# A change to a kernel

A Trainium2 kernel in raw Bass. Each change is traced through the code before it is run; then its result is given, and at the end why.

## The inputs

From the reference program:

~~~python
kernel_name = 'mk_cond_resid_d1_seqx_r2_14ba42'
~~~

The reference program's inputs, by name, type and shape:

~~~text
x: float32 [16, 512, 512]
cond_64: float32 [16, 64]
mask_BxS_bf1: bool [16, 512]
L0_cond_g_norm: float32 [512]
L0_cond_Wq: float32 [512, 1024]
L0_cond_Wkv: float32 [512, 128]
L0_cond_q_scale: float32 [64]
L0_cond_k_scale: float32 [64]
L0_cond_null_attn_bias: float32 [16]
L0_cond_w0: float32 [1, 512]
L0_cond_b0: float32 [512]
L0_cond_g0: float32 [512]
L0_cond_w1: float32 [512, 512]
L0_cond_b1: float32 [512]
L0_cond_g1: float32 [512]
L0_cond_w2: float32 [512, 16]
L0_cond_b2: float32 [16]
L0_cond_Wout: float32 [1024, 512]
L0_cond_g_out: float32 [512]
~~~

## The kernel

This version passes the check below. Parts that the changes do not touch are left out, as marked.

~~~python
import concourse.bass as bass
from concourse import mybir
from contextlib import ExitStack
def cond_attention_kernel(nc, x, cond, mask, g_norm, wq, wkv, q_scale, k_scale, null_bias,
                          w0, b0, g0, w1, b1, g1, w2, b2, wout, g_out, table_dram, out):
    f32, f32r, u8 = mybir.dt.float32, mybir.dt.float32r, mybir.dt.uint8
    ALU = mybir.AluOpType
    ACT = mybir.ActivationFunctionType
    AX = mybir.AxisListType
    P = 128
    B, S, D = x.shape
    NT = S // P
    TILES = B * NT
    DC = D // P
    DH = q_scale.shape[0]
    H = null_bias.shape[0]
    INNER = H * DH
    PAIRS = H // 2
    HALF = INNER // 2
    KVN = 2 * DH + H
    QUAD = 4
# ... lines 22 to 37 stand in the diff
    with ctx:
        def sb(name, shape, dt=f32):
            return ctx.enter_context(nc.sbuf_tensor(name, shape, dt))
        def sem(name):
            return ctx.enter_context(nc.semaphore(name))
        wq_h, wq_l = sb("wq_h", [P, DC, INNER], f32r), sb("wq_l", [P, DC, INNER], f32r)
        wk_h, wk_l = sb("wk_h", [P, DC, KVN], f32r), sb("wk_l", [P, DC, KVN], f32r)
        wo_h, wo_l = sb("wo_h", [P, PAIRS, D], f32r), sb("wo_l", [P, PAIRS, D], f32r)
        bias = sb("bias", [P, H, S])
        null_w = sb("null_w", [96, D], f32r)
        ident, flip = sb("ident", [P, P]), sb("flip", [P, P])
        g_out_b = sb("g_out_b", [P, D])
        qk_scale = sb("qk_scale", [P, DH])
        neg_null_bias = sb("neg_null_bias", [P, H])
        neg_half = sb("neg_half", [P, H + 1])
        x_in = sb("x_in", [P, 4, D])
        x_norm = sb("x_norm", [P, D])
        xT_h, xT_l = sb("xT_h", [P, DC, P], f32r), sb("xT_l", [P, DC, P], f32r)
        kv = sb("kv", [P, 2, KVN])
        q_raw = sb("q_raw", [P, INNER])
        k_squares = sb("k_squares", [P, DH])
        norm2 = sb("norm2", [P, 2, H + 1])
        norm2c = sb("norm2c", [P, 2, H + 1])
        rnorm = sb("rnorm", [P, 2, H + 1])
        q_norm = sb("q_norm", [P, H // 2, 2, DH])
        k_norm = sb("k_norm", [P, 2, DH])
# ... lines 64 to 70 stand in the diff
        neg_max, sums, null_e = sb("neg_max", [P, 2, H]), sb("sums", [P, 2, H]), sb("null_e", [P, 2, H])
        null_d, den, rden = sb("null_d", [P, 2, H]), sb("den", [P, 2, H]), sb("rden", [P, 2, H])
        null_p = sb("null_p", [P, 2, 3, 32])
        null_pT = sb("null_pT", [96, P], f32r)
        oT_h, oT_l = sb("oT_h", [P, PAIRS, P], f32r), sb("oT_l", [P, PAIRS, P], f32r)
        y = sb("y", [P, 2, D])
        x_st, x_mv, x_ve, x_rs = sb("x_st", [P, 6]), sb("x_mv", [P, 2]), sb("x_ve", [P, 1]), sb("x_rs", [P, 1])
        o_st, o_mv, o_ve, o_rs = sb("o_st", [P, 6]), sb("o_mv", [P, 2]), sb("o_ve", [P, 1]), sb("o_rs", [P, 1])
        g_norm_c, b2_c, v_null = sb("g_norm_c", [P, DC]), sb("b2_c", [H, 1]), sb("v_null", [P, 1])
        w2_sb, pos = sb("w2_sb", [P, DC, H]), sb("pos", [P, NT])
        s_st, s_mv, s_ve, s_rs = sb("s_st", [P, NT, 6]), sb("s_mv", [P, NT, 2]), sb("s_ve", [P, NT]), sb("s_rs", [P, NT])
        psum = [ctx.enter_context(nc.psum_tensor(f"bank{i}", [P, 512], f32)) for i in range(8)]
        score_bank, pT_bank, o_bank, m0, m1 = psum[0:SR], psum[SR:SR + 2], psum[5], psum[6], psum[7]
        x_loaded = [sem(f"x_loaded{i}") for i in range(4)]
        y_stored = [sem(f"y_stored{i}") for i in range(2)]
        mask_loaded = sem("mask_loaded")
        xT_made, kv_made, qT_made = sem("xT_made"), sem("kv_made"), sem("qT_made")
        kT_made, null_pT_made, out_made = sem("kT_made"), sem("null_pT_made"), sem("out_made")
# ... lines 89 to 101 stand in the diff
        x_rs_done, rnorm_done, null_s_done, neg_null_s_done = sem("x_rs_done"), sem("rnorm_done"), sem("null_s_done"), sem("neg_null_s_done")
        scaled, null_p_done, v_copied, o_rs_done = sem("scaled"), sem("null_p_done"), sem("v_copied"), sem("o_rs_done")
        passed = sem("passed")
        null_pT_hi = sem("null_pT_hi")
        dma_wq, dma_wout, dma_wkv, dma_small, dma_mlp = sem("dma_wq"), sem("dma_wout"), sem("dma_wkv"), sem("dma_small"), sem("dma_mlp")
        table_stored, table_back = sem("table_stored"), [sem(f"table_back{i}") for i in range(4)]
        zeroed, table_tail, ident_made, pos_made = sem("zeroed"), sem("table_tail"), sem("ident_made"), sem("pos_made")
        k_null_ve, k_null_rs, v_null_placed = sem("k_null_ve"), sem("k_null_rs"), sem("v_null_placed")
        mlp_link, mlp_ve, mlp_rs, mlp_affine = sem("mlp_link"), sem("mlp_ve"), sem("mlp_rs"), sem("mlp_affine")
        mlp_tanh, mlp_silu, hT_made, hT_ready, h2_made = sem("mlp_tanh"), sem("mlp_silu"), sem("hT_made"), sem("hT_ready"), sem("h2_made")
        wqh_made, wkh_made, woh_made, wk_null = sem("wqh_made"), sem("wkh_made"), sem("woh_made"), sem("wk_null")
        dve_staged = sem("dve_staged")
        null_w_made, null_w_ready = sem("null_w_made"), sem("null_w_ready")
        null_w_hi, null_w_lo = sem("null_w_hi"), sem("null_w_lo")
        table_made, table_ready = sem("table_made"), sem("table_ready")
        flipped, bias_even, bias_odd = sem("flipped"), sem("bias_even"), sem("bias_odd")
# ... lines 118 to 131 left out
        def need(eng, semaphore, value):
            if not isinstance(value, int) or value > 0:
                eng.wait_ge(semaphore, value)
        def need_apart(eng, semaphore, value):
            need(eng, semaphore, value)
            if not isinstance(value, int):
                eng.sem_inc(passed, 1)
        def tile_of(b, j):
            return b * NT + j
        def real(b, j, offset=0):
            return not isinstance(b, int) or 0 <= b * NT + j + offset < TILES
        def where(b, j, offset):
            return b + (j + offset) // NT, (j + offset) % NT
# ... lines 145 to 151 left out
                        step(b, j, h)
            for t in range((B - 1) * NT, B * NT + 1):
                for h in range(H):
                    step(t // NT, t % NT, h)
        def ring_before(s, ring):
            return s - ring if s >= ring else max(o for o in range(NT * H) if o % ring == s % ring) - NT * H
        def head_at(b, j, h, lag):
# ... lines 159 to 164 stand in the diff
        def _(sp):
            def bcast(ap, n=P):
                return ap.partition_broadcast(n)
            sp.dma_start(g_norm_c[:], g_norm.rearrange("(c p) -> p c", p=P), allow_slow_non_contiguous=True).then_inc(dma_small, 16)
            sp.dma_start(k_null, bcast(cond[0, :])).then_inc(dma_small, 16)
            sp.dma_start(qk_tmp[:, 0, :], bcast(q_scale)).then_inc(dma_small, 16)
            sp.dma_start(qk_tmp[:, 1, :], bcast(k_scale)).then_inc(dma_small, 16)
            for i in range(2):
                sp.dma_start(v_null[i * DH:(i + 1) * DH, :], cond[1, :].rearrange("(p a) -> p a", a=1)).then_inc(dma_small, 16)
            sp.dma_start(neg_null_bias[:], bcast(null_bias)).then_inc(dma_small, 16)
            sp.dma_start(b2_c[:], b2.rearrange("(p a) -> p a", a=1)).then_inc(dma_small, 16)
            sp.dma_start(g_out_b[:], bcast(g_out)).then_inc(dma_small, 16)
            for place, w in ((mlp_w0, w0[0, :]), (mlp_b[0], b0), (mlp_g[0], g0), (mlp_b[1], b1), (mlp_g[1], g1)):
                sp.dma_start(place, bcast(w)).then_inc(dma_mlp, 16)
            sp.dma_start(mlp_w1, w1.rearrange("(c p) n -> p c n", p=P)).then_inc(dma_mlp, 16)
            sp.dma_start(w2_sb[:], w2.rearrange("(c p) n -> p c n", p=P)).then_inc(dma_mlp, 16)
            sp.dma_start(wq_stage, wq.rearrange("(c p) n -> p c n", p=P)).then_inc(dma_wq, 16)
            sp.dma_start(wkv_f[:, :, 0:2 * DH], wkv.rearrange("(c p) n -> p c n", p=P)).then_inc(dma_wkv, 16)
            sp.dma_start(wout_stage, wout.rearrange("(c p) n -> p c n", p=P)).then_inc(dma_wout, 16)
            sp.dma_start(x_in[:, 0, :], x_v[0, 0]).then_inc(x_loaded[0], 16)
            sp.wait_ge(table_ready, 1)
            sp.wait_ge(table_tail, 1)
            sp.dma_start(table_dram, table).then_inc(table_stored, 16)
            sp.wait_ge(table_stored, 16)
            sp.wait_ge(dve_staged, 3)
            sp.wait_ge(wqh_made, DC)
            sp.wait_ge(woh_made, 1)
            sp.wait_ge(null_w_made, 1)
            for i in range(4):
                hs = H // 4
                src = bass.AP(table_dram.tensor, i * hs * TW, [[1, P], [TW, hs], [1, S]])
                sp.dma_start(probs[:, i * hs:(i + 1) * hs, :], src).then_inc(table_back[i], 16)
            def step(b, j, h):
                if h == 0 and real(b, j, 3):
# ... lines 199 to 206 stand in the diff
                    need_apart(sp, y_done, tile_of(bb, jj) + 1)
                    sp.dma_start(out_v[bb, jj], y[:, jj % 2, :]).then_inc(y_stored[jj % 2], 16)
            run(sp, step)
            for i in range(2):
                sp.wait_ge(y_stored[i], 16 * TILES // 2)
        @block.tensor
        def _(pe):
            pe.wait_ge(v_null_placed, 1)
            pe.wait_ge(dma_wout, 16)
            for p in range(PAIRS):
                last = nc.tensor.matmul(psum[7][0:H, :], v_null_sel[:, p, :], wout_stage[:, p, :], start=(p == 0), stop=(p == PAIRS - 1))
            last.then_inc(null_w_made, 1)
            pe.wait_ge(ident_made, 2)
            pe.wait_ge(dma_mlp, 7 * 16)
            for layer in range(2):
# ... lines 222 to 224 left out
                for c in range(DC):
                    for t in range(NT):
                        last = nc.tensor.transpose(psum[4 * layer + c][:, t * P:(t + 1) * P], mlp_h[:, t, c * P:(c + 1) * P], ident[:])
                    last.then_inc(hT_made, 1)
                pe.wait_ge(hT_ready, DC * (layer + 1))
                if layer == 0:
                    for t in range(NT):
                        for c in range(DC):
                            last = nc.tensor.matmul(psum[t][:], hT[:, c, t * P:(t + 1) * P], mlp_w1[:, c, :], start=(c == 0), stop=(c == DC - 1))
                        last.then_inc(h2_made, 1)
            for c in range(DC):
                last = nc.tensor.matmul(psum[0][0:H, :], w2_sb[:, c, :], hT[:, c, :], start=(c == 0), stop=(c == DC - 1))
# ... lines 237 to 249 left out
            def three(dst, a_h, a_l, b_h, b_l, first, last):
                nc.tensor.matmul(dst, a_h, b_h, start=first, stop=False)
                nc.tensor.matmul(dst, a_h, b_l, start=False, stop=False)
                return nc.tensor.matmul(dst, a_l, b_h, start=False, stop=last)
            def piece(b, j, h):
                up, (ub, uj) = real(b, j, 1), where(b, j, 1)
                U = tile_of(ub, uj)
                down, (ob, oj) = real(b, j, -1), where(b, j, -1)
                O = tile_of(ob, oj)
                if h == X_AT and up:
                    need(pe, x_norm_done, U + 1)
                    need(pe, z_done, U - 2)
                    for c in range(DC):
                        last = nc.tensor.transpose(m1[:, c * P:(c + 1) * P], x_norm[:, c * P:(c + 1) * P], ident[:])
                    last.then_inc(xT_made, 1)
                if h == KV_AT and up:
                    need(pe, xTl_ready, U + 1)
# ... lines 267 to 313 stand in the diff
                if there:
                    s = tile_of(bb, jj) * H + hh
                    need(pe, scaled, tile_of(bb, jj) * PAIRS + hh // 2 + 1)
                    need(pe, pT_odd if hh % 2 else pT_even, tile_of(bb, jj) * PAIRS + hh // 2)
                    for k in range(jj + 1):
# ... lines 319 to 337 stand in the diff
                if real(b, j):
# ... lines 339 to 352 stand in the diff
            for t in range(NT):
                act.wait_ge(mlp_affine, t + 1)
                if t == 3:
                    act.wait_ge(mlp_silu, 1)
                nc.scalar.activation(tanh[t % 3], mlp_h[:, t, :], ACT.Tanh, scale=0.5).then_inc(mlp_tanh, 1)
            act.wait_ge(dma_wq, 16)
            act.wait_ge(dma_small, 9 * 16)
            for c in range(DC):
                nc.scalar.activation(wq_h[:, c, :], wq_stage[:, c, :], ACT.Copy, scale=g_norm_c[:, c:c + 1]).then_inc(wqh_made, 1)
            for layer in range(2):
                for c in range(DC):
# ... lines 364 to 366 left out
                    nc.scalar.activation(hT[:, c, :], psum[4 * layer + c][:], ACT.Copy, scale=0.5).then_inc(hT_ready, 1)
                if layer == 0:
                    act.wait_ge(dma_wout, 16)
                    nc.scalar.activation(wo_h[:].rearrange("p c n -> p (c n)"), wout_stage.rearrange("p c n -> p (c n)"), ACT.Copy).then_inc(woh_made, 1)
                    act.wait_ge(null_w_made, 1)
                    act.wait_ge(zeroed, 6)
                    for i in range(2):
                        nc.scalar.activation(null_w[32 * i:32 * i + H, :], psum[7][0:H, :], ACT.Copy).then_inc(null_w_hi, 1)
# ... lines 375 to 377 left out
                    nc.scalar.activation(null_w[64:64 + H, :], null_w_tmp, ACT.Copy).then_inc(null_w_ready, 1)
                    for c in range(DC):
                        nc.scalar.activation(wk_h[:, c, :], wkv_f[:, c, :], ACT.Copy, scale=g_norm_c[:, c:c + 1]).then_inc(wkh_made, 1)
# ... lines 381 to 383 left out
                        nc.scalar.activation(tanh[(t + 1) % 3], mlp_h[:, t, :], ACT.Tanh, scale=0.5).then_inc(mlp_tanh, 1)
            for h in range(0, H, 2):
                act.wait_ge(flipped, h + 1)
                nc.scalar.activation(bias[:, h, :], psum[h % 8][:], ACT.Copy).then_inc(bias_even, 1)
            def step(b, j, h):
                bb, jj, hh, there = head_at(b, j, h, LAG_T)
# ... lines 390 to 445 stand in the diff
                    nc.scalar.activation(probs[:, h, 0:n], probs[:, h, 0:n], ACT.Exp, bias=neg_max[:, j % 2, h:h + 1],
                                         scale=-1.0, accum_out=sums[:, j % 2, h:h + 1]).then_inc(exp_done, 1)
                    if h % QUAD == QUAD - 1:
                        q = slice(h - QUAD + 1, h + 1)
                        need(act, null_d_done, T * QUAD + h // QUAD + 1)
                        nc.scalar.activation(null_e[:, j % 2, q], null_d[:, j % 2, q], ACT.Exp).then_inc(null_e_done, 1)
            run(act, step)
        @block.vector
        def _(dve):
# ... lines 455 to 492 left out
            for c in range(DC):
# ... lines 494 to 499 left out
                last = nc.vector.scalar_tensor_tensor(wq_l[:, c, :], wq_stage[:, c, :], g_norm_c[:, c:c + 1], wq_h[:, c, :], ALU.mult, ALU.subtract)
            last.then_inc(dve_staged, 1)
            dve.wait_ge(null_w_hi, 2)
            lo_half(nc.vector, null_w_tmp, psum[7][0:H, :], null_w[0:H, :]).then_inc(null_w_lo, 1)
# ... lines 504 to 508 left out
            lo_half(nc.vector, wo_l[:].rearrange("p c n -> p (c n)"), wout_stage.rearrange("p c n -> p (c n)"),
                    wo_h[:].rearrange("p c n -> p (c n)")).then_inc(dve_staged, 1)
            dve.wait_ge(table_made, 1)
            nc.vector.memset(table[:, S:TW], MASKED).then_inc(table_tail, 1)
            nc.vector.tensor_scalar(table[:, 0:S], psum[0][0:H, :], b2_c[:], None, ALU.add).then_inc(table_ready, 1)
            dve.wait_ge(wkh_made, DC)
            for c in range(DC):
                last = nc.vector.scalar_tensor_tensor(wk_l[:, c, :], wkv_f[:, c, :], g_norm_c[:, c:c + 1], wk_h[:, c, :], ALU.mult, ALU.subtract)
            last.then_inc(dve_staged, 1)
            for h in range(1, H, 2):
                dve.wait_ge(flipped, h + 1)
                nc.vector.tensor_copy(bias[:, h, :], psum[h % 8][:]).then_inc(bias_odd, 1)
            def step(b, j, h):
                bb, jj, hh, there = head_at(b, j, h, LAG_T)
# ... lines 523 to 529 stand in the diff
                U = tile_of(ub, uj)
# ... lines 531 to 546 stand in the diff
                if up and h == KV_AT + 5:
                    need(dve, k_rnorm_done, U + 1)
                    need(dve, kT_made, U)
                    need(dve, kv_copied, U + 1)
# ... lines 551 to 567 stand in the diff
                        vb, vj = where(b, j, QT_TILE[i])
                        V = tile_of(vb, vj)
# ... lines 570 to 581 stand in the diff
                    if h == 10:
                        need(dve, x_loaded[lj], 16 * (lb + 1))
                        nc.vector.bn_stats(x_st[:], x_in[:, lj, :]).then_inc(x_st_done, 1)
                        need_apart(dve, x_st_done, L + 1)
                        nc.vector.bn_aggr(x_mv[:], x_st[:]).then_inc(x_mv_done, 1)
                        need(dve, x_mv_done, L + 1)
                        nc.vector.tensor_scalar(x_ve[:], x_mv[:, 1:2], LN_EPS, None, ALU.add).then_inc(x_ve_done, 1)
                    if h == 13:
                        need(dve, x_rs_done, L + 1)
                        need(dve, xT_made, L)
                        nc.vector.tensor_scalar(x_norm[:], x_in[:, lj, :], x_mv[:, 0:1], x_rs[:], ALU.subtract, ALU.mult).then_inc(x_norm_done, 1)
                ob, oj = where(b, j, -1)
                O = tile_of(ob, oj)
                if real(b, j, -1) and h == OUT_DONE + 1:
                    need(dve, out_made, O + 1)
                    nc.vector.bn_stats(o_st[:], m1[:]).then_inc(o_st_done, 1)
                    need_apart(dve, o_st_done, O + 1)
                    nc.vector.bn_aggr(o_mv[:], o_st[:]).then_inc(o_mv_done, 1)
                    need(dve, o_mv_done, O + 1)
                    nc.vector.tensor_scalar(o_ve[:], o_mv[:, 1:2], LN_EPS, None, ALU.add).then_inc(o_ve_done, 1)
                if real(b, j, -1) and h == OUT_DONE + 2:
                    need(dve, y_stored[oj % 2], 16 * (ob * (NT // 2) + oj // 2))
                    nc.vector.scalar_tensor_tensor(y[:, oj % 2, :], m1[:], o_mv[:, 0:1], g_out_b[:], ALU.subtract, ALU.mult).then_inc(z_done, 1)
# ... lines 605 to 622 stand in the diff
                        need(dve, neg_null_s_done, T + 1)
                    need(dve, scores_made, T * H + h + 1)
                    need_apart(dve, pT_made, (T - 1) * H + h + 1)
                    nc.vector.tensor_tensor_reduce(out=probs[:, h, 0:n], in0=score_bank[(j * H + h) % SR][:, 0:n],
                                                   in1=bias[:, h, S - n:S], scale=-1.0,
                                                   scalar=neg_null_s[:, j % 2, h:h + 1], op0=ALU.add, op1=ALU.min,
                                                   accum_out=neg_max[:, j % 2, h:h + 1]).then_inc(biased, 1)
                    if h % QUAD == QUAD - 1:
                        q = slice(h - QUAD + 1, h + 1)
                        need(dve, biased, T * H + h + 1)
                        nc.vector.tensor_tensor(null_d[:, j % 2, q], neg_max[:, j % 2, q], neg_null_s[:, j % 2, q], ALU.subtract).then_inc(null_d_done, 1)
                qb, qj, qh, there = head_at(b, j, h, 1)
# ... lines 635 to 647 left out
        def _(pool):
# ... lines 649 to 663 left out
            for layer in range(2):
                pool.wait_ge(mlp_ve, layer + 1)
                nc.gpsimd.tensor_tensor(s_rs[:], s_ve[:], neg_half[:, 0:NT], ALU.pow).then_inc(mlp_rs, 1)
            def step(b, j, h):
                qb, qj, qh, there = head_at(b, j, h, 1)
                if there and h % QUAD == 0:
                    T, n = tile_of(qb, qj), (qj + 1) * P
                    need(pool, rden_done, T * 4 + qh // QUAD + 1)
                    for i in range(2):
                        lo = qh - 3 + 2 * i
                        nc.gpsimd.tensor_tensor(probs[:, lo:lo + 2, 0:n], probs[:, lo:lo + 2, 0:n],
                                                rden[:, qj % 2, lo:lo + 2].unsqueeze(2).to_broadcast([P, 2, n]), ALU.mult).then_inc(scaled, 1)
                        if i == 0:
                            q = slice(qh - 3, qh + 1)
                            need(pool, null_pT_made, T - 1)
                            nc.gpsimd.tensor_tensor(null_p[:, qj % 2, :, q], null_e[:, qj % 2, q].unsqueeze(1).to_broadcast([P, 3, QUAD]),
                                                    rden[:, qj % 2, q].unsqueeze(1).to_broadcast([P, 3, QUAD]), ALU.mult).then_inc(null_p_done, 1)
                up, (ub, uj) = real(b, j, 1), where(b, j, 1)
                U = tile_of(ub, uj)
# ... lines 683 to 702 stand in the diff
                    nc.gpsimd.tensor_tensor(x_rs[:], x_ve[:], neg_half[:, 0:1], ALU.pow).then_inc(x_rs_done, 1)
                if real(b, j, -1) and h == OUT_DONE + 1:
                    ob, oj = where(b, j, -1)
                    need(pool, o_ve_done, tile_of(ob, oj) + 1)
                    nc.gpsimd.tensor_tensor(o_rs[:], o_ve[:], neg_half[:, 0:1], ALU.pow).then_inc(o_rs_done, 1)
            run(pool, step)
# ... lines 709 to 711 left out
def kernel(**inputs):
# ... lines 713 to 723 left out
    S, H = inputs['x'].shape[1], inputs['L0_cond_null_attn_bias'].shape[0]
# ... lines 725 to 729 left out
~~~

## The check

Each version is built for the chip and then run in the instruction-level simulator with its race detector on. The run must end, and the outputs must be finite and agree with the reference within bounds. A version can fail by a data race, a semaphore race, a deadlock, NaN or inf, wrong values, a read of memory that it has not written, or a refusal by the build. The simulator fills memory that was never written with NaN and refuses most reads of bytes that still belong to an earlier tile. The race detector takes semaphore waits and drains, with what follows from them, as order. Queue order serves between TensorE's matmuls and transposes, except in the row-tile case below; on another engine it does not order a compute instruction's write after an earlier compute instruction's read, whatever the distance. It also counts as data races, when nothing orders them, two engines on one PSUM bank and 32-partition quadrant, reads included; two matmuls from different row tiles of one tiling mode into one bank and quadrant; and two Pool instructions in which different Q7 cores both read or both write the same 16 partitions, the cores being counted from each operand's start partition. A wait on an engine's compute instruction covers its earlier compute instructions. Most reads of SBUF or PSUM bytes last written under another tensor's name are refused, padding included.

## Change 1, to the kernel above

~~~diff
--- before.py
+++ after.py
@@ -22,16 +22,14 @@
     TW = S + P
     SCALE, LN_EPS, L2_EPS = 8.0, 1e-5, 1e-12
     MASKED = -1.5e38
-    LAG_T, LAG_V = 8, 10
+    LAG_T, LAG_V = 8, 9
     TR, PR, SR = 16, 4, 3
-    X_AT, KV_AT, NULL_AT, KT_AT = 1, 3, 8, 11
-    Q_AT = ((7, 8), (5, 6))
-    Q_DONE = (8, 6)
+    X_AT, KV_AT, KT_AT, NULL_AT = 1, 3, 11, 11
+    Q_AT = ((5, 6), (7, 8))
+    Q_DONE = (6, 8)
     OUT_AT, OUT_DONE = (10, 11, 12, 13), 13
-    NORM_AT, NORM_TILE = (12, 1), (1, 0)
-    K_IN_AT = 15
-    QT_AT = (14, 0, 2, 4)
-    QT_TILE = (1, 0, 0, 0)
+    NORM_AT, NORM_TILE = (11, 13, 15, 1), (1, 1, 1, 0)
+    QT_AT, QT_TILE = (14, 0, 2, 4), (1, 0, 0, 0)
     x_v = x.rearrange("b (t p) d -> b t p d", p=P)
     out_v = out.rearrange("b (t p) d -> b t p d", p=P)
     ctx = ExitStack()
@@ -64,7 +62,8 @@
         null_s = sb("null_s", [P, H])
         neg_null_s = sb("neg_null_s", [P, 2, H])
         q_hh, q_l1 = sb("q_hh", [P, H, P], f32r), sb("q_l1", [P, H, P], f32r)
-        k_hl, k_hm, k_new = sb("k_hl", [P, S], f32r), sb("k_hm", [P, S], f32r), sb("k_new", [P, 2, P], f32r)
+        k_hl, k_hm = sb("k_hl", [P, S], f32r), sb("k_hm", [P, S], f32r)
+        k_first = sb("k_first", [P, 2, P], f32r)
         v = sb("v", [P, NT, DH])
         mask_u8 = sb("mask_u8", [P, S], u8)
         probs = sb("probs", [P, TR + PR, S])
@@ -89,13 +88,13 @@
         scores_made, pT_made, pv_made = sem("scores_made"), sem("pT_made"), sem("pv_made")
         xTh_ready, kv_copied, k_sq = sem("xTh_ready"), sem("kv_copied"), sem("k_sq")
         q_copied = [sem(f"q_copied{i}") for i in range(2)]
-        k_new_hi, k_new_ready, k_norm2c_done, k_rnorm_done = sem("k_new_hi"), sem("k_new_ready"), sem("k_norm2c_done"), sem("k_rnorm_done")
+        k_hl_lo, oT_used, k_norm2c_done, k_rnorm_done = sem("k_hl_lo"), sem("oT_used"), sem("k_norm2c_done"), sem("k_rnorm_done")
         q_made, q_sq, norm2_done = ([sem(f"{n}{i}") for i in range(2)] for n in ("q_made", "q_sq", "norm2_done"))
         qTh_ready, kTh_ready, null_pT_ready = sem("qTh_ready"), sem("kTh_ready"), sem("null_pT_ready")
         exp_done, null_e_done, pT_even, oTh_ready = sem("exp_done"), sem("null_e_done"), sem("pT_even"), sem("oTh_ready")
         x_st_done, x_mv_done, x_ve_done, x_norm_done = sem("x_st_done"), sem("x_mv_done"), sem("x_ve_done"), sem("x_norm_done")
         xTl_ready, norm2c_done, q_norm_done = sem("xTl_ready"), sem("norm2c_done"), sem("q_norm_done")
-        k_norm_done, qTl_ready, kTl_ready, mask_ready = sem("k_norm_done"), sem("qTl_ready"), sem("kTl_ready"), sem("mask_ready")
+        k_norm_done, qTl_ready, kTl_ready, k_first_copied = sem("k_norm_done"), sem("qTl_ready"), sem("kTl_ready"), sem("k_first_copied")
         biased, null_d_done, den_done, rden_done = sem("biased"), sem("null_d_done"), sem("den_done"), sem("rden_done")
         pT_odd, oTl_ready = sem("pT_odd"), sem("oTl_ready")
         o_st_done, o_mv_done, o_ve_done, z_done, y_done = sem("o_st_done"), sem("o_mv_done"), sem("o_ve_done"), sem("z_done"), sem("y_done")
@@ -159,6 +158,10 @@
             off, hh = (h - lag) // H, (h - lag) % H
             bb, jj = where(b, j, off)
             return bb, jj, hh, real(b, j, off)
+        def new_keys(uj):
+            if uj == 0:
+                return k_first[:, 0, :], k_first[:, 1, :]
+            return k_hl[:, uj * P:(uj + 1) * P], k_hm[:, uj * P:(uj + 1) * P]
         def lo_half(eng, dst, src, hi):
             return eng.tensor_tensor(dst, src, hi.bitcast(f32), ALU.subtract)
         @block.sync
@@ -199,8 +202,8 @@
                     bb, jj = where(b, j, 3)
                     need_apart(sp, y_done, tile_of(bb, jj) - 4 + 1)
                     sp.dma_start(x_in[:, jj, :], x_v[bb, jj]).then_inc(x_loaded[jj], 16)
-                if h == 0 and j == 2 and real(b, j, 2):
-                    need_apart(sp, mask_ready, b + 1)
+                if h == 14 and j == 2 and real(b, j, 2):
+                    need_apart(sp, kTl_ready, tile_of(b, j) + 2)
                     sp.dma_start(mask_u8[:], bcast(mask[b + 1, :])).then_inc(mask_loaded, 16)
                 if h == H - 1 and real(b, j, -1):
                     bb, jj = where(b, j, -1)
@@ -267,47 +270,52 @@
                     for c in range(DC):
                         last = three(m1[:, 0:KVN], xT_h[:, c, :], xT_l[:, c, :], wk_h[:, c, :], wk_l[:, c, :], c == 0, c == DC - 1)
                     last.then_inc(kv_made, 1)
-                for half, bank in ((0, m0), (1, m1)):
+                for half, bank in ((0, m1), (1, m0)):
                     if h in Q_AT[half] and up:
                         part = Q_AT[half].index(h)
-                        if part == 0 and half:
-                            need(pe, kv_copied, U + 1)
-                        if part == 0 and not half:
-                            need(pe, qTl_ready, 4 * U)
+                        if part == 0:
+                            need(pe, qTl_ready if half else kv_copied, 4 * U if half else U + 1)
                         cols = slice(half * HALF, (half + 1) * HALF)
                         per = DC // len(Q_AT[half])
                         for c in range(part * per, part * per + per):
                             last = three(bank[:], xT_h[:, c, :], xT_l[:, c, :], wq_h[:, c, cols], wq_l[:, c, cols], c == 0, c == DC - 1)
                         if h == Q_DONE[half]:
                             last.then_inc(q_made[half], 1)
+                if h == NULL_AT and down:
+                    need(pe, null_p_done, 4 * O + 4)
+                    if up:
+                        need(pe, norm2_done[1], U + 1)
+                    else:
+                        need(pe, qTl_ready, 4 * O + 4)
+                    nc.tensor.transpose(m0[0:96, P:2 * P], null_p[:, oj % 2].rearrange("p a h -> p (a h)"), ident[:]).then_inc(null_pT_made, 1)
                 if h == KT_AT and up:
                     need(pe, k_norm_done, U + 1)
-                    need(pe, norm2_done[0], U + 1)
+                    need(pe, norm2_done[1], U + 1)
                     nc.tensor.transpose(m0[:, 0:P], k_norm[:].rearrange("p a d -> p (a d)"), ident[:]).then_inc(kT_made, 1)
                 for i in range(4):
                     if h == QT_AT[i] and real(b, j, QT_TILE[i]):
                         V = tile_of(*where(b, j, QT_TILE[i]))
-                        need(pe, q_norm_done, 2 * V + i // 2 + 1)
+                        need(pe, q_norm_done, 4 * V + i + 1)
                         if i == 0:
-                            need(pe, k_new_ready, V + 1)
+                            need(pe, k_hl_lo, V + 1)
+                            need(pe, null_pT_ready, V - 1)
                         else:
                             need(pe, qTl_ready, 4 * V + i)
                         for k in range(4):
                             last = nc.tensor.transpose(m0[:, k * P:(k + 1) * P], q_norm[:, (i * 4 + k) % 8].rearrange("p a d -> p (a d)"), ident[:])
                         last.then_inc(qT_made, 1)
-                if h == NULL_AT and down:
-                    need(pe, null_p_done, 4 * O + 4)
-                    if up:
-                        need(pe, norm2_done[1], U + 1)
-                    nc.tensor.transpose(m1[0:96, 0:P], null_p[:, oj % 2].rearrange("p a h -> p (a h)"), ident[:]).then_inc(null_pT_made, 1)
                 if h in OUT_AT and down:
                     part, per = OUT_AT.index(h), PAIRS // len(OUT_AT)
-                    if part == 0:
+                    if part == 0 and up:
+                        need(pe, norm2_done[0], U + 1)
+                    if part == 0 and not up:
+                        need(pe, z_done, O)
+                    need(pe, oTl_ready, 4 * O + part + 1)
+                    for p in range(part * per, part * per + per):
+                        last = three(m1[:], oT_h[:, p, :], oT_l[:, p, :], wo_h[:, p, :], wo_l[:, p, :], p == 0, False)
+                    last.then_inc(oT_used, 1)
+                    if h == OUT_DONE:
                         need(pe, null_pT_ready, O + 1)
-                    need(pe, oTl_ready, 2 * O + 1 + (part * per) // 4)
-                    for p in range(part * per, part * per + per):
-                        three(m1[:], oT_h[:, p, :], oT_l[:, p, :], wo_h[:, p, :], wo_l[:, p, :], p == 0, False)
-                    if h == OUT_DONE:
                         nc.tensor.matmul(m1[:], null_pT[:], null_w[:], start=False, stop=True).then_inc(out_made, 1)
             def step(b, j, h):
                 bb, jj, hh, there = head_at(b, j, h, LAG_T)
@@ -319,19 +327,17 @@
                         last = nc.tensor.transpose(pT_bank[hh % 2][:, k * P:(k + 1) * P], probs[:, hh, k * P:(k + 1) * P], ident[:])
                     last.then_inc(pT_made, 1)
                 bb, jj, hh, there = head_at(b, j, h, LAG_V)
-                if there and hh % 2:
-                    T, m = tile_of(bb, jj), hh // 2
-                    need(pe, pT_even, T * PAIRS + m + 1)
-                    need(pe, pT_odd, T * PAIRS + m + 1)
-                    if m == 0:
+                if there and hh % QUAD == QUAD - 1:
+                    T, g = tile_of(bb, jj), hh // QUAD
+                    need(pe, pT_even, T * PAIRS + 2 * g + 2)
+                    need(pe, pT_odd, T * PAIRS + 2 * g + 2)
+                    if g == 0:
                         need(pe, v_copied, T + 1)
-                    if m % 4 == 0:
-                        need(pe, oTl_ready, 2 * T + m // 4)
-                    c = (m % 4) * P
+                    need(pe, oTl_ready, 4 * T + g)
                     for k in range(jj + 1):
                         for i in range(2):
-                            last = nc.tensor.matmul(o_bank[i * DH:(i + 1) * DH, c:c + P], v[:, k, :],
-                                                    probs[:, TR + (hh - 1 + i) % PR, k * P:(k + 1) * P],
+                            last = nc.tensor.matmul(o_bank[i * DH:(i + 1) * DH, 0:2 * P], v[:, k, :],
+                                                    probs[:, TR + i:TR + PR:2, k * P:(k + 1) * P],
                                                     start=(k == 0), stop=(k == jj))
                     last.then_inc(pv_made, 1)
                 piece(b, j, h)
@@ -339,14 +345,17 @@
                     T, n = tile_of(b, j), (j + 1) * P
                     if h == 0:
                         need(pe, kTl_ready, T + 1)
-                        need(pe, mask_ready, b + 1)
+                        need(pe, kTh_ready, T + 1)
+                        if j == 1:
+                            need(pe, k_first_copied, b + 1)
                     if h % QUAD == 0:
                         need(pe, qTl_ready, 4 * T + h // QUAD + 1)
                     before = ring_before(j * H + h, SR)
                     need(pe, biased, b * NT * H + before + 1)
                     bank = score_bank[(j * H + h) % SR]
-                    nc.tensor.matmul(bank[:, 0:n], q_hh[:, h, :], k_hl[:, 0:n], start=True, stop=False)
-                    nc.tensor.matmul(bank[:, 0:n], q_l1[:, h, :], k_hm[:, 0:n], start=False, stop=True).then_inc(scores_made, 1)
+                    hl, hm = (k_hl[:, 0:n], k_hm[:, 0:n]) if j else new_keys(0)
+                    nc.tensor.matmul(bank[:, 0:n], q_hh[:, h, :], hl, start=True, stop=False)
+                    nc.tensor.matmul(bank[:, 0:n], q_l1[:, h, :], hm, start=False, stop=True).then_inc(scores_made, 1)
             run(pe, step)
         @block.scalar
         def _(act):
@@ -390,56 +399,62 @@
                 if there and hh % 2 == 0:
                     T = tile_of(bb, jj)
                     need(act, pT_made, T * H + hh + 1)
-                    need(act, pv_made, T * PAIRS + hh // 2 - PR // 2 + 1)
+                    need(act, pv_made, T * 4 + hh // QUAD)
                     n = (jj + 1) * P
                     nc.scalar.activation(probs[:, TR + hh % PR, 0:n], pT_bank[0][:, 0:n], ACT.Copy).then_inc(pT_even, 1)
                 up, (ub, uj) = real(b, j, 1), where(b, j, 1)
                 U = tile_of(ub, uj)
-                if up and h == X_AT + 1:
+                if up and h == X_AT:
                     need(act, xT_made, U + 1)
                     nc.scalar.activation(xT_h[:].rearrange("p c n -> p (c n)"), m1[:], ACT.Copy).then_inc(xTh_ready, 1)
-                if up and h == KV_AT + 1:
+                if up and h == KV_AT:
                     need(act, kv_made, U + 1)
                     need(act, v_copied, U - 1)
                     nc.scalar.activation(kv[:, uj % 2, :], m1[:, 0:KVN], ACT.Copy).then_inc(kv_copied, 1)
                     need(act, kv_copied, U + 1)
                     nc.scalar.activation(k_squares[:], kv[:, uj % 2, 0:DH], ACT.Square,
                                          accum_out=norm2[:, uj % 2, H:H + 1]).then_inc(k_sq, 1)
-                for half, bank in ((0, m0), (1, m1)):
-                    if up and h == Q_DONE[half] + 1:
+                for half, bank in ((0, m1), (1, m0)):
+                    if up and h == Q_DONE[half]:
                         need(act, q_made[half], U + 1)
-                        need(act, q_norm_done, 2 * U)
+                        need(act, q_norm_done, 4 * U - 2 + 2 * half)
                         nc.scalar.activation(q_raw[:, half * HALF:(half + 1) * HALF], bank[:], ACT.Copy).then_inc(q_copied[half], 1)
                         need(act, q_copied[half], U + 1)
                         nc.scalar.activation(bank[:], bank[:], ACT.Square).then_inc(q_sq[half], 1)
                 for i in range(4):
-                    if h == QT_AT[i] + 1 and real(b, j, QT_TILE[i]):
+                    if h == QT_AT[i] and real(b, j, QT_TILE[i]):
                         V = tile_of(*where(b, j, QT_TILE[i]))
                         need(act, qT_made, 4 * V + i + 1)
                         need(act, scores_made, (V - 1) * H + 4 * i + 4)
                         nc.scalar.activation(q_hh[:, 4 * i:4 * i + 4, :].rearrange("p c n -> p (c n)"), m0[:], ACT.Copy).then_inc(qTh_ready, 1)
-                for grp, at in ((0, 2), (1, 10)):
-                    if real(b, j, -1) and h == at:
-                        ob, oj = where(b, j, -1)
-                        O = tile_of(ob, oj)
-                        need(act, pv_made, O * PAIRS + 4 * grp + 4)
-                        need(act, out_made, O)
-                        nc.scalar.activation(oT_h[:, grp * 4:grp * 4 + 4, :].rearrange("p c n -> p (c n)"), o_bank[:], ACT.Copy).then_inc(oTh_ready, 1)
-                if real(b, j, -1) and h == NULL_AT + 1:
+                ob, oj, hh, there = head_at(b, j, h, LAG_V)
+                if there and hh % QUAD == QUAD - 1:
+                    O, g = tile_of(ob, oj), hh // QUAD
+                    need(act, pv_made, 4 * O + g + 1)
+                    need(act, oT_used, 4 * (O - 1) + g + 1)
+                    nc.scalar.activation(oT_h[:, 2 * g:2 * g + 2, :].rearrange("p c n -> p (c n)"), o_bank[:, 0:2 * P], ACT.Copy).then_inc(oTh_ready, 1)
+                if real(b, j, -1) and h == NULL_AT:
                     ob, oj = where(b, j, -1)
                     need(act, null_pT_made, tile_of(ob, oj) + 1)
+                    if up:
+                        need(act, kT_made, U + 1)
                     need(act, out_made, tile_of(ob, oj))
-                    nc.scalar.activation(null_pT[:], m1[0:96, 0:P], ACT.Copy).then_inc(null_pT_hi, 1)
-                if up and h == KT_AT + 1:
+                    nc.scalar.activation(null_pT[:], m0[0:96, P:2 * P], ACT.Copy).then_inc(null_pT_hi, 1)
+                if up and h == KT_AT:
+                    hl, hm = new_keys(uj)
                     need(act, kT_made, U + 1)
-                    need(act, kTl_ready, U)
-                    nc.scalar.activation(k_new[:, 0, :], m0[:, 0:P], ACT.Copy).then_inc(k_new_hi, 1)
-                if up and h == K_IN_AT:
                     if uj == 0:
-                        need(act, scores_made, U * H)
-                    need(act, k_new_hi, U + 1)
-                    nc.scalar.activation(k_hm[0:DH, uj * P:(uj + 1) * P], k_new[0:DH, 0, :].bitcast(f32), ACT.Copy)
-                    nc.scalar.activation(k_hl[0:DH, uj * P:(uj + 1) * P], k_new[0:DH, 0, :].bitcast(f32), ACT.Copy).then_inc(kTh_ready, 1)
+                        need(act, scores_made, (U - 3) * H)
+                        need(act, k_first_copied, ub)
+                    else:
+                        need(act, scores_made, (U - uj) * H)
+                    nc.scalar.activation(hl[0:DH, :], m0[0:DH, 0:P], ACT.Copy)
+                    nc.scalar.activation(hm, m0[:, 0:P], ACT.Copy).then_inc(kTh_ready, 1)
+                if real(b, j) and j == 0 and h == 3:
+                    need(act, scores_made, tile_of(b, j) * H)
+                    need(act, kTl_ready, tile_of(b, j) + 1)
+                    nc.scalar.activation(k_hl[:, 0:P], k_first[:, 0, :].bitcast(f32), ACT.Copy)
+                    nc.scalar.activation(k_hm[:, 0:P], k_first[:, 1, :].bitcast(f32), ACT.Copy).then_inc(k_first_copied, 1)
                 if real(b, j):
                     T, n = tile_of(b, j), (j + 1) * P
                     need(act, biased, T * H + h + 1)
@@ -523,7 +538,7 @@
                 if there and hh % 2:
                     T = tile_of(bb, jj)
                     need(dve, pT_made, T * H + hh + 1)
-                    need(dve, pv_made, T * PAIRS + hh // 2 - PR // 2 + 1)
+                    need(dve, pv_made, T * 4 + hh // QUAD)
                     n = (jj + 1) * P
                     nc.vector.tensor_copy(probs[:, TR + hh % PR, 0:n], pT_bank[1][:, 0:n]).then_inc(pT_odd, 1)
                 up, (ub, uj) = real(b, j, 1), where(b, j, 1)
@@ -531,16 +546,15 @@
                 if up and h == X_AT + 1:
                     need(dve, xTh_ready, U + 1)
                     lo_half(nc.vector, xT_l[:].rearrange("p c n -> p (c n)"), m1[:], xT_h[:].rearrange("p c n -> p (c n)")).then_inc(xTl_ready, 1)
-                for half, bank in ((0, m0), (1, m1)):
+                for half, bank in ((0, m1), (1, m0)):
                     if up and h == Q_DONE[half] + 1:
                         need(dve, q_sq[half], U + 1)
                         nc.vector.tensor_reduce(norm2[:, uj % 2, half * 8:half * 8 + 8],
                                                 bank[:].rearrange("p (a d) -> p a d", d=DH),
                                                 AX.X, ALU.add).then_inc(norm2_done[half], 1)
-                if up and h == Q_DONE[0] + 2:
-                    for half in range(2):
                         need(dve, norm2_done[half], U + 1)
-                    nc.vector.tensor_scalar(norm2c[:, uj % 2, 0:H], norm2[:, uj % 2, 0:H], L2_EPS ** 2, None, ALU.max).then_inc(norm2c_done, 1)
+                        nc.vector.tensor_scalar(norm2c[:, uj % 2, half * 8:half * 8 + 8], norm2[:, uj % 2, half * 8:half * 8 + 8],
+                                                L2_EPS ** 2, None, ALU.max).then_inc(norm2c_done, 1)
                 if up and h == KV_AT + 2:
                     need(dve, k_sq, U + 1)
                     nc.vector.tensor_scalar(norm2c[:, uj % 2, H:H + 1], norm2[:, uj % 2, H:H + 1], L2_EPS ** 2, None, ALU.max).then_inc(k_norm2c_done, 1)
@@ -551,17 +565,17 @@
                     nc.vector.scalar_tensor_tensor(k_norm[:], kv[:, uj % 2, 0:DH].unsqueeze(1).to_broadcast([P, 2, DH]),
                                                    rnorm[:, uj % 2, H:H + 1], qk_scale[:].unsqueeze(1).to_broadcast([P, 2, DH]),
                                                    ALU.mult, ALU.mult).then_inc(k_norm_done, 1)
-                for half in range(2):
-                    if h == NORM_AT[half] and real(b, j, NORM_TILE[half]):
-                        vb, vj = where(b, j, NORM_TILE[half])
+                for i in range(4):
+                    if h == NORM_AT[i] and real(b, j, NORM_TILE[i]):
+                        vb, vj = where(b, j, NORM_TILE[i])
                         V = tile_of(vb, vj)
-                        need(dve, rnorm_done, V + 1)
-                        need(dve, qT_made, 4 * V + 2 * half)
-                        r = rnorm[:, vj % 2, half * 8:half * 8 + 8]
-                        for i in range(2):
-                            last = nc.vector.tensor_tensor(q_norm[:, :, i, :],
-                                                           q_raw[:, half * HALF:(half + 1) * HALF].rearrange("p (a d) -> p a d", d=DH),
-                                                           r.unsqueeze(2).to_broadcast([P, 8, DH]), ALU.mult)
+                        need(dve, rnorm_done, 2 * V + i // 2 + 1)
+                        need(dve, qT_made, 4 * V + i - 1)
+                        slot = slice(4 * (i % 2), 4 * (i % 2) + 4)
+                        for copy in range(2):
+                            last = nc.vector.tensor_tensor(q_norm[:, slot, copy, :],
+                                                           q_raw[:, 4 * i * DH:4 * (i + 1) * DH].rearrange("p (a d) -> p a d", d=DH),
+                                                           rnorm[:, vj % 2, 4 * i:4 * i + 4].unsqueeze(2).to_broadcast([P, 4, DH]), ALU.mult)
                         last.then_inc(q_norm_done, 1)
                 for i in range(4):
                     if h == QT_AT[i] + 1 and real(b, j, QT_TILE[i]):
@@ -570,12 +584,12 @@
                         need(dve, qTh_ready, 4 * V + i + 1)
                         lo_half(nc.vector, q_l1[0:DH, 4 * i:4 * i + 4, :].rearrange("p c n -> p (c n)"), m0[0:DH, :],
                                 q_hh[0:DH, 4 * i:4 * i + 4, :].rearrange("p c n -> p (c n)")).then_inc(qTl_ready, 1)
-                for grp, at in ((0, 2), (1, 10)):
-                    if real(b, j, -1) and h == at:
-                        ob, oj = where(b, j, -1)
-                        need(dve, oTh_ready, 2 * tile_of(ob, oj) + grp + 1)
-                        lo_half(nc.vector, oT_l[:, grp * 4:grp * 4 + 4, :].rearrange("p c n -> p (c n)"), o_bank[:],
-                                oT_h[:, grp * 4:grp * 4 + 4, :].rearrange("p c n -> p (c n)")).then_inc(oTl_ready, 1)
+                ob, oj, hh, there = head_at(b, j, h, LAG_V + 1)
+                if there and hh % QUAD == QUAD - 1:
+                    O, g = tile_of(ob, oj), hh // QUAD
+                    need(dve, oTh_ready, 4 * O + g + 1)
+                    lo_half(nc.vector, oT_l[:, 2 * g:2 * g + 2, :].rearrange("p c n -> p (c n)"), o_bank[:, 0:2 * P],
+                            oT_h[:, 2 * g:2 * g + 2, :].rearrange("p c n -> p (c n)")).then_inc(oTl_ready, 1)
                 if real(b, j, 2):
                     lb, lj = where(b, j, 2)
                     L = tile_of(lb, lj)
@@ -605,18 +619,16 @@
                 if real(b, j, -1) and h == NULL_AT + 1:
                     ob, oj = where(b, j, -1)
                     need(dve, null_pT_hi, tile_of(ob, oj) + 1)
-                    lo_half(nc.vector, null_pT[32:64, :], m1[32:64, 0:P], null_pT[32:64, :]).then_inc(null_pT_ready, 1)
+                    if up:
+                        need(dve, kTh_ready, U + 1)
+                    lo_half(nc.vector, null_pT[32:64, :], m0[32:64, P:2 * P], null_pT[32:64, :]).then_inc(null_pT_ready, 1)
                 if up and h == KT_AT + 1:
-                    need(dve, k_new_hi, U + 1)
-                    lo_half(nc.vector, k_new[DH:P, 1, :], m0[DH:P, 0:P], k_new[DH:P, 0, :]).then_inc(k_new_ready, 1)
-                if up and h == K_IN_AT:
-                    if uj == 0:
-                        need(dve, mask_loaded, 16 * (ub + 1))
-                        need(dve, scores_made, U * H)
-                        nc.vector.tensor_scalar(k_hm[DH:P, :], mask_u8[DH:P, :], 1.0, -MASKED, ALU.subtract, ALU.mult).then_inc(mask_ready, 1)
-                    need(dve, k_new_ready, U + 1)
+                    hl, hm = new_keys(uj)
                     need(dve, kTh_ready, U + 1)
-                    nc.vector.tensor_copy(k_hl[DH:P, uj * P:(uj + 1) * P], k_new[DH:P, 1, :].bitcast(f32)).then_inc(kTl_ready, 1)
+                    lo_half(nc.vector, hl[DH:P, :], m0[DH:P, 0:P], hm[DH:P, :]).then_inc(k_hl_lo, 1)
+                    need(dve, mask_loaded, 16 * (ub + 1))
+                    need(dve, k_hl_lo, U + 1)
+                    nc.vector.tensor_scalar(hm[DH:P, :], mask_u8[DH:P, uj * P:(uj + 1) * P], 1.0, -MASKED, ALU.subtract, ALU.mult).then_inc(kTl_ready, 1)
                 if real(b, j):
                     T, n = tile_of(b, j), (j + 1) * P
                     if h == 0:
@@ -683,20 +695,23 @@
                 if up and h == KV_AT + 2:
                     need(pool, k_norm2c_done, U + 1)
                     nc.gpsimd.tensor_tensor(rnorm[:, uj % 2, H:H + 1], norm2c[:, uj % 2, H:H + 1], neg_half[:, 0:1], ALU.pow).then_inc(k_rnorm_done, 1)
-                if up and h == Q_DONE[0] + 2:
-                    need(pool, norm2c_done, U + 1)
-                    nc.gpsimd.tensor_tensor(rnorm[:, uj % 2, 0:H], norm2c[:, uj % 2, 0:H], neg_half[:, 0:H], ALU.pow).then_inc(rnorm_done, 1)
+                if real(b, j) and h == (3 if j else 10):
+                    T = tile_of(b, j)
+                    if j == 0:
+                        need(pool, pv_made, T * 4)
+                    need_apart(pool, kv_copied, T + 1)
+                    nc.gpsimd.tensor_copy(v[:, j, :], kv[:, j % 2, DH:2 * DH]).then_inc(v_copied, 1)
+                for half in range(2):
+                    if up and h == Q_DONE[half] + 3 - half:
+                        part = slice(half * 8, half * 8 + 8)
+                        need(pool, norm2c_done, 2 * U + half + 1)
+                        nc.gpsimd.tensor_tensor(rnorm[:, uj % 2, part], norm2c[:, uj % 2, part], neg_half[:, 0:8], ALU.pow).then_inc(rnorm_done, 1)
+                if up and h == Q_DONE[1] + 2:
                     need(pool, kv_copied, U + 1)
-                    need(pool, rnorm_done, U + 1)
+                    need(pool, rnorm_done, 2 * U + 2)
                     nc.gpsimd.tensor_tensor(null_s[:], kv[:, uj % 2, 2 * DH:KVN], rnorm[:, uj % 2, 0:H], ALU.mult).then_inc(null_s_done, 1)
                     need(pool, null_s_done, U + 1)
                     nc.gpsimd.tensor_tensor(neg_null_s[:, uj % 2, :], neg_null_bias[:], null_s[:], ALU.subtract).then_inc(neg_null_s_done, 1)
-                if real(b, j) and h == 10:
-                    T = tile_of(b, j)
-                    if j == 0:
-                        need(pool, pv_made, T * PAIRS)
-                    need_apart(pool, kv_copied, T + 1)
-                    nc.gpsimd.tensor_copy(v[:, j, :], kv[:, j % 2, DH:2 * DH]).then_inc(v_copied, 1)
                 if real(b, j, 2) and h == 11:
                     lb, lj = where(b, j, 2)
                     need(pool, x_ve_done, tile_of(lb, lj) + 1)
~~~

### Trace

1. Hunks in order.
 - Constants: LAG_V 10→9. Q halves swap banks (half 0 in m1 at h=5,6; half 1 in m0 at h=7,8). NULL_AT=11 together with KT. Norms go in four quarters.
 - `k_new`→`k_first`, same shape. Semaphores `k_hl_lo`, `oT_used`, `k_first_copied` replace three others.
 - `new_keys`. Mask DMA moves to h=14 behind `kTl_ready`.
 - PE: q banks, null transpose into m0[0:96,128:256], QT waits, OUT per quarter, PV per four heads, score operands.
 - ACT: copies one step earlier, oT per quarter, keys straight into place, copy of `k_first`.
 - DVE: `norm2c` per half, q_norm quarters, oT_l, keys and mask. Pool: v copy earlier for j>0, rnorm per half.

2. Space: `k_first` is [P,2,P] f32r like `k_new`, so there is no growth. Three semaphores leave and three enter.

3. PV slots. Head hh is copied to slot TR+hh%4, so group g fills 0..3. `probs[:, TR + i:TR + PR:2, ...]` gives slots 0,2 for i=0 and 1,3 for i=1, 256 columns into o_bank[i*64..,0:256]: pairs 2g, 2g+1. Each 64-row half has its own quadrants, so the `start` flags do not clear each other. The moving operand is [128,2,128] against a 2-D output: counts agree, 256 ≤ 512. The Trainium skill does not say whether the builder wants equal ranks; no printed line refuses it.

4. PV timing. Head 4g+3 is transposed at lag 8, and PV of g follows one step later. Overwriting by head 4g+4 waits `pv_made, T * 4 + hh // QUAD` = 4T+g+1. In that step PE issues transpose 4g+4 and then PV g, whose wait asks only for copies up to 4g+3. No cycle there.

5. o_bank and oT. PV waits `oTl_ready, 4 * T + g`, so both readers of the last group are done. ACT at h=12,0,4,8 waits `pv_made` 4O+g+1 and `oT_used` 4(O-1)+g+1. OUT part g at h=10+g reads pairs 2g,2g+1 after `oTl_ready` 4O+g+1; its last matmul increments `oT_used`. DVE writes oT_l after `oTh_ready`, which inherits `oT_used`. For O=0 the latter is at most 0 and skipped.

6. m1 in one tile: x transpose h=1, KV h=3, q half 0 at h=5,6, OUT h=10..13. KV waits `xTl_ready`; q waits `kv_copied`; OUT waits `norm2_done[0]` U+1, the last reader. Next x waits `z_done, U - 2`, which at the next tile is the count through the tile just output. Without `up`, `z_done, O` covers the earlier output.

7. m0: q half 1 waits `qTl_ready` 4U. NULL and KT both wait `norm2_done[1]`. Could ACT read the null part while PE writes keys? ACT waits `kT_made, U + 1` first. Could DVE read nulls while ACT reads keys? DVE waits `kTh_ready, U + 1`, on ACT's last m0 copy. QT 0 waits `k_hl_lo` V+1 and `null_pT_ready` V-1; O=U-2 gives count O+1=V-1. Counts match.

8. m0 without `up`, at t=TILES-1: NULL waits `qTl_ready` only 4O+4, which omits this tile's own quarters 1..3. Is quarter 3 (DVE at h=5) still reading? PE's score at h=10 waited for `biased` of h=7, a later DVE instruction, and DVE's read had waited for `qTh_ready`. Since a wait on a compute instruction covers earlier compute instructions of that engine, both reads are ordered. At t=TILES the wait is 4·TILES, and OUT of the previous tile had waited `null_pT_ready`.

9. Keys. ACT writes hl[0:64] and all of hm; `kTh_ready` sits on the second. DVE makes hl[64:128] = m0 − hm, waits `k_hl_lo`, then puts the mask into hm[64:128]. k_norm holds two copies, so row 64+d carries key d. Scores wait `kTl_ready` and `kTh_ready` T+1.

10. Overwriting keys. uj=1: last reader is tile U-2 (j=3 of the batch before), and `(U - 1) * H` covers it. uj=2,3 wait for no less than that tile. uj=0 writes `k_first`, read by scores of U-4 (`(U-3)*H`) and by ACT's own copy (`k_first_copied, ub`). That copy, at j=0 h=3, waits `scores_made` T*H and `kTl_ready` T+1; PE waits `k_first_copied` b+1 at j=1, while tile 0 reads `k_first` alone. All bytes of columns 0:128 come from the two full copies.

11. Mask. At t=-2 (b=-1,j=2), real(b,2,2) gives tile 0 and the wait value is 0, so mask 0 loads if the run starts there; the range lines are left out, but tile 0's x statistics need that tile too. For later b, `tile_of(b,2)+2` counts the j=3 mask read, the last of the batch. DVE waits `mask_loaded` 16(ub+1) at j=3 h=12, after SP's load at j=2 h=14.

12. Q norms. Quarter i uses slot 4(i%2), matching PE's `(i * 4 + k) % 8`. Writing waits `qT_made` 4V+i-1, the quarter two before. q_raw half 0 waits 4U-2, half 1 waits 4U: exactly the readers. `norm2c_done` rises at h=7 and h=9; Pool uses 2U+1 at h=9 and 2U+2 at h=10. `rnorm_done` 2V+i//2+1 fits. Pool's next rnorm write follows `null_s_done`; DVE readers are covered through a later `norm2c_done`.

13. v: j=0 waits `pv_made` 4T at h=10, PV's last being h=8. For j>0 at h=3, slot j's old readers are all in the former batch, already covered by that earlier Pool wait. kv is overwritten after `v_copied` U-1. `need_apart` remains there.

14. Deadlock trial around h=11..14: PE 11 needs DVE up to 9 and Pool's nulls from h=0. ACT 11 needs PE 11. DVE 12 needs ACT 11 and score 12. PE 13 needs DVE 12; PE 14 needs DVE 12; ACT 14 needs PE 14. At h=3, ACT's `scores_made` T*H concerns the tile before. Each edge points backwards.

15. Forecast: no fault was found in the printed lines. The riskiest access is the null transpose sharing m0 with the keys, closed by `need(act, kT_made, U + 1)`, `need(dve, kTh_ready, U + 1)` and `need(pe, null_pT_ready, V - 1)`. A small doubt stays over the strided PV operand. A pass is expected.

Verdict before the run: it passes the check (chance of passing: 82 in 100).

### Result

The version passed the check.

## Why change 1 passed

A near version failed with a data race:

~~~text
PsumBankConflict: PSUM bank conflict (core 0): Activation READ(bank5) and the earlier PE WRITE(bank5) both use PSUM bank 5, partitions 0-31, and nothing orders them: the earlier instruction is PE instruction #221 and engine Activation is only synchronized with PE instructions through #217.
Prior Instruction I-523 :  PE Matmult wait:S[pT_odd]>=3 out=[dt.float32@bank5_set+256:[[512, 64], [1, 128]]] in=[dt.float32@probs_set+8192:[[10240, 128], [1, 128]], dt.float32@v_set:[[256, 128], [1, 64]]] start_tensor_calc=True stop_tensor_calc=True tile_size=(128, 64) tile_position=(0, 0) 
[cut]
~~~

From that version to this one (the hunks that bear on the fault; 10 others are left out):

~~~diff
--- before.py
+++ after.py
@@ -31,5 +31,4 @@
     NORM_AT, NORM_TILE = (11, 13, 15, 1), (1, 1, 1, 0)
     QT_AT, QT_TILE = (14, 0, 2, 4), (1, 0, 0, 0)
-    O_AT, O_TILE = (14, 1, 5, 9), (0, -1, -1, -1)
     x_v = x.rearrange("b (t p) d -> b t p d", p=P)
     out_v = out.rearrange("b (t p) d -> b t p d", p=P)
@@ -327,17 +328,15 @@
                     last.then_inc(pT_made, 1)
                 bb, jj, hh, there = head_at(b, j, h, LAG_V)
-                if there and hh % 2:
-                    T, m = tile_of(bb, jj), hh // 2
-                    need(pe, pT_even, T * PAIRS + m + 1)
-                    need(pe, pT_odd, T * PAIRS + m + 1)
-                    if m == 0:
+                if there and hh % QUAD == QUAD - 1:
+                    T, g = tile_of(bb, jj), hh // QUAD
+                    need(pe, pT_even, T * PAIRS + 2 * g + 2)
+                    need(pe, pT_odd, T * PAIRS + 2 * g + 2)
+                    if g == 0:
                         need(pe, v_copied, T + 1)
-                    if m % 2 == 0:
-                        need(pe, oTl_ready, 4 * T + m // 2 - 1)
-                    c = (m % 4) * P
+                    need(pe, oTl_ready, 4 * T + g)
                     for k in range(jj + 1):
                         for i in range(2):
-                            last = nc.tensor.matmul(o_bank[i * DH:(i + 1) * DH, c:c + P], v[:, k, :],
-                                                    probs[:, TR + (hh - 1 + i) % PR, k * P:(k + 1) * P],
+                            last = nc.tensor.matmul(o_bank[i * DH:(i + 1) * DH, 0:2 * P], v[:, k, :],
+                                                    probs[:, TR + i:TR + PR:2, k * P:(k + 1) * P],
                                                     start=(k == 0), stop=(k == jj))
                     last.then_inc(pv_made, 1)
@@ -429,11 +428,17 @@
                         need(act, scores_made, (V - 1) * H + 4 * i + 4)
                         nc.scalar.activation(q_hh[:, 4 * i:4 * i + 4, :].rearrange("p c n -> p (c n)"), m0[:], ACT.Copy).then_inc(qTh_ready, 1)
-                for g in range(4):
-                    if real(b, j, O_TILE[g]) and h == O_AT[g]:
-                        O = tile_of(*where(b, j, O_TILE[g]))
-                        cols = slice((g % 2) * 2 * P, (g % 2 + 1) * 2 * P)
-                        need(act, pv_made, O * PAIRS + 2 * g + 2)
-                        need(act, out_made, O)
-                        nc.scalar.activation(oT_h[:, 2 * g:2 * g + 2, :].rearrange("p c n -> p (c n)"), o_bank[:, cols], ACT.Copy).then_inc(oTh_ready, 1)
+                ob, oj, hh, there = head_at(b, j, h, LAG_V)
+                if there and hh % QUAD == QUAD - 1:
+                    O, g = tile_of(ob, oj), hh // QUAD
+                    need(act, pv_made, 4 * O + g + 1)
+                    need(act, oT_used, 4 * (O - 1) + g + 1)
+                    nc.scalar.activation(oT_h[:, 2 * g:2 * g + 2, :].rearrange("p c n -> p (c n)"), o_bank[:, 0:2 * P], ACT.Copy).then_inc(oTh_ready, 1)
+                if real(b, j, -1) and h == NULL_AT:
+                    ob, oj = where(b, j, -1)
+                    need(act, null_pT_made, tile_of(ob, oj) + 1)
+                    if up:
+                        need(act, kT_made, U + 1)
+                    need(act, out_made, tile_of(ob, oj))
+                    nc.scalar.activation(null_pT[:], m0[0:96, P:2 * P], ACT.Copy).then_inc(null_pT_hi, 1)
                 if up and h == KT_AT:
                     hl, hm = new_keys(uj)
@@ -585,11 +585,10 @@
                         lo_half(nc.vector, q_l1[0:DH, 4 * i:4 * i + 4, :].rearrange("p c n -> p (c n)"), m0[0:DH, :],
                                 q_hh[0:DH, 4 * i:4 * i + 4, :].rearrange("p c n -> p (c n)")).then_inc(qTl_ready, 1)
-                for g in range(4):
-                    at, off = (O_AT[g] + 1) % H, O_TILE[g]
-                    if real(b, j, off) and h == at:
-                        cols = slice((g % 2) * 2 * P, (g % 2 + 1) * 2 * P)
-                        need(dve, oTh_ready, 4 * tile_of(*where(b, j, off)) + g + 1)
-                        lo_half(nc.vector, oT_l[:, 2 * g:2 * g + 2, :].rearrange("p c n -> p (c n)"), o_bank[:, cols],
-                                oT_h[:, 2 * g:2 * g + 2, :].rearrange("p c n -> p (c n)")).then_inc(oTl_ready, 1)
+                ob, oj, hh, there = head_at(b, j, h, LAG_V + 1)
+                if there and hh % QUAD == QUAD - 1:
+                    O, g = tile_of(ob, oj), hh // QUAD
+                    need(dve, oTh_ready, 4 * O + g + 1)
+                    lo_half(nc.vector, oT_l[:, 2 * g:2 * g + 2, :].rearrange("p c n -> p (c n)"), o_bank[:, 0:2 * P],
+                            oT_h[:, 2 * g:2 * g + 2, :].rearrange("p c n -> p (c n)")).then_inc(oTl_ready, 1)
                 if real(b, j, 2):
                     lb, lj = where(b, j, 2)
~~~

The easiest place to break was `o_bank`, PSUM bank 5, where PV writes meet the readers ACT and DVE. The near version split the bank by columns: `c = (m % 4) * P`, with `need(pe, oTl_ready, 4 * T + m // 2 - 1)`. The named matmul waits `pT_odd` for 3, so T=0 and m=2. It writes from column 256 in partitions 0-63. Its `oTl_ready` value is 0, so no wait is issued.

The ACT read is likely that of group 0, columns 0:256, released by `pv_made` 2; the message cuts off before naming its operand. The columns are disjoint, but the bank and quadrant are the same. The message calls that a conflict, and the Trainium skill's PSUM page says a different address in one bank and quadrant still collides on trn2.

Here every group uses `o_bank[:, 0:2 * P]`, and PE first waits `need(pe, oTl_ready, 4 * T + g)`. Group 1 of tile 0 waits for 1, an increment on DVE's read, which itself waited `oTh_ready` from ACT's read. ACT in turn waits `pv_made` 4·O+g+1. The bank thus has one user at a time. The kernel before the change had the same protection over four pairs: `need(pe, oTl_ready, 2 * T + m // 4)`.

The trace in hindsight. Step 5 decided it: `oTl_ready, 4 * T + g` leaves no reader of the last group. The trace ranked m0 as the riskiest access; the near run broke in bank 5, which step 5 had closed.

Step 8 is false in one count: "omits this tile's own quarters 1..3". At t=TILES-1, O=t-1 and 4O+4=4t, so all four quarters, 0..3, are omitted. Its closing argument through `biased` of h=7 covers quarter 0 too.

Step 11 rested partly on the left-out start of `run`. The pass settles step 15's doubt about the strided PV operand for the build and the simulator only; a chip run is not run.

To carry over. When matmul output and its evacuation share a PSUM bank by column halves, check that each new write waits for every reader of that bank and quadrant, or that the reader waits for that write, not only for readers of its own columns.
